# A change to a kernel

A Trainium2 kernel in raw Bass. Each change is traced through the code before it is run; then its result is given, and at the end why.

## The inputs

From the reference program:

~~~python
kernel_name = 'mk_seq_postln_d2_jaxref_r8_7d7fcf'
~~~

The reference program's inputs, by name, type and shape:

~~~text
L0_attn_x: float32 [8, 256, 128]
L0_attn_Wq: float32 [128, 128]
L0_attn_bq: float32 [128]
L0_attn_Wk: float32 [128, 128]
L0_attn_bk: float32 [128]
L0_attn_Wv: float32 [128, 128]
L0_attn_bv: float32 [128]
L0_attn_Wo: float32 [128, 128]
L0_attn_bo: float32 [128]
L0_ffn_Ws: float32 [128, 8]
L0_ffn_bs: float32 [8]
L0_ffn_W1: float32 [8, 128, 512]
L0_ffn_b1: float32 [8, 512]
L0_ffn_W2: float32 [8, 512, 128]
L0_ffn_b2: float32 [8, 128]
L1_attn_Wq: float32 [128, 128]
L1_attn_bq: float32 [128]
L1_attn_Wl: float32 [128, 32]
L1_attn_bl: float32 [32]
L1_attn_Wk: float32 [32, 128]
L1_attn_bk: float32 [128]
L1_attn_Wv: float32 [32, 128]
L1_attn_bv: float32 [128]
L1_attn_Wo: float32 [128, 128]
L1_attn_bo: float32 [128]
L1_ffn_keys: float32 [16, 128]
L1_ffn_w1: float32 [16, 512, 128]
L1_ffn_b1: float32 [16, 512]
L1_ffn_w2: float32 [16, 128, 512]
L1_ffn_b2: float32 [16, 128]
L1_ffn_rw: float32 [16, 128]
L1_ffn_rb: float32 [16]
~~~

## The kernel

This version passes the check below. Parts that the changes do not touch are left out, as marked.

~~~python
from contextlib import ExitStack
import numpy as np
import concourse.bass as bass
from concourse import mybir
F32 = mybir.dt.float32
F16 = mybir.dt.float16
BF16 = mybir.dt.bfloat16
I32 = mybir.dt.int32
ALU = mybir.AluOpType
ACT = mybir.ActivationFunctionType
AX = mybir.AxisListType
P = 128
TOK = 2048
# ... lines 14 to 22 left out
SCALE = float(np.float32(1.0) / np.sqrt(np.float32(HD)))
EPS = 1e-5
E0, E1 = 8, 16
F = 512
NF = F // P
CAP = TOK // E0
TOPK = 4
LAT = 32
CH = 512
NROWS = [E0 * NT, E1 * NT]
KT = [n // P for n in NROWS]
NJT = [E0 * CAP // P, TOK * TOPK // P + E1]
DUMMY = TOK
# ... lines 36 to 42 stand in the diff
            12: [12], 13: [13], 14: [14], 15: [15]}.get(u, [])
def soft_units_alone(u):
    return soft_units(2) + soft_units(3) if u == 1 else soft_units(u + 2) if u > 1 else []
def program(nc, d):
    ctx = ExitStack()
    with ctx:
        def sb(name, shape, dt=F32):
            return ctx.enter_context(nc.sbuf_tensor(name, shape, dt))
        def sem(name):
            return ctx.enter_context(nc.semaphore(name))
        ident = sb("ident", [P, P])
# ... lines 54 to 57 left out
        bits = sb("bits", [P, NBITS // 2 * 4], I32)
# ... lines 59 to 82 left out
        XT = sb("XT", [P, TOK])
# ... lines 84 to 92 left out
        rt1 = sb("rt1", [P, 2, 2 * P])
# ... lines 94 to 115 left out
        eqb = sb("eqb", [P, NT, E0], BF16)
# ... lines 117 to 119 left out
        cnt = sb("cnt", [P, E0], BF16)
# ... lines 121 to 128 left out
        thr = sb("thr", [P, 1])
        thr_wide = sb("thr_wide", [P, P])
        cand = sb("cand", [P, 4])
        need = sb("need", [P, E0])
# ... lines 133 to 144 stand in the diff
        slice_of = [Y[:, :, :], XB[:, :, :]] + [Wflat[:, TOK * i:TOK * (i + 1)].rearrange("p (t c) -> p t c", c=P)
                                                for i in range(2)]
        triX = sb("triX", [P, P + 1], BF16)
        triC = sb("triC", [P, P + 1], BF16)
        same_e = sb("same_e", [P, P], BF16)
        before = sb("before", [P, P], BF16)
# ... lines 151 to 154 left out
        dtok = sb("dtok", [P, 2])
        dexp = sb("dexp", [P, 2, P], F16)
        slot_in = sb("slot_in", [P, P], F16)
        tile_at = sb("tile_at", [P, NJT[1]])
        slot_at = sb("slot_at", [P, NJT[1]])
        pcol = sb("pcol", [P, 4])
        selz = sb("selz", [P, 1 + E1 * NT], BF16)
        nrow = sb("nrow", [P, 2], BF16)
        padi = sb("padi", [P, 2], I32)
        padf = sb("padf", [P, 2])
        padb = sb("padb", [P, 2], BF16)
        lo = sb("lo", [P, 2])
        padp = sb("padp", [P, 2])
# ... lines 168 to 184 stand in the diff
        consts_in = sem("consts_in")
        weights_in = sem("weights_in")
        first_in = sem("first_in")
        x_in = sem("x_in")
# ... lines 189 to 252 left out
        w_in = sem("w_in")
# ... lines 254 to 256 left out
        ne_done = sem("ne_done")
        pad_ready = sem("pad_ready")
        lo_done = sem("lo_done")
        indj_ready = sem("indj_ready")
        ej_done = sem("ej_done")
        ej_ready = sem("ej_ready")
        scratch_in = sem("scratch_in")
        xs_in = [sem("xs_in0"), sem("xs_in1")]
        even_back = sem("even_back")
        odd_back = [sem(f"odd_back{i}") for i in range(4)]
        ind_ready = sem("ind_ready")
# ... lines 268 to 274 stand in the diff
        slice_back = [sem(f"slice_back{i}") for i in range(4)]
        pair_ready = sem("pair_ready")
        slot_open = sem("slot_open")
        tp_done = sem("tp_done")
        xsT_ready = sem("xsT_ready")
        h_done = sem("h_done")
        gelu_done = sem("gelu_done")
# ... lines 282 to 288 stand in the diff
            return (qk, rt1)[par] if lay == 1 else qk
        def st_bank(b, v):
            return bank[(STB + S1B)[v % 4] if last_batch(b) else STB[v % 2]]
        def last_batch(b):
            return isinstance(b, int) and b == NB - 1
        def proj_bank(b, t):
            return bank[2 * b + t if isinstance(b, int) and b < 2 else M5]
        def latent_bank(b):
            return bank[OTB if isinstance(b, int) and b == 1 else M5]
        xs = [d["xs0"], d["xs1"]]
        sums_d = [d["sum00"], d["sum01"]]
        def wait_for(engine, semaphore, value):
            if not (isinstance(value, int) and value <= 0):
# ... lines 302 to 321 stand in the diff
            engine.wait_ge(xn_dve, NT // 2 * n)
            engine.wait_ge(xn_act, NT // 2 * n)
        def is_tile(lay, j):
            return not isinstance(j, int) or 0 <= j < NJT[lay]
        block = ctx.enter_context(nc.Block())
        v4 = lambda t: t[:, :, :].rearrange("p t (h x) -> p t h x", x=HD)
        def rope(engine, lay, b, par):
            g = b + NB * lay
            engine.wait_ge(qkv_ready, 2 * g + 2)
            n = 2 * P // HD
            cos = ropec[:, :, :].unsqueeze(2).to_broadcast([P, 2, n, HD])
            sin = ropes[:, :, :].unsqueeze(2).to_broadcast([P, 2, n, HD])
            hh = HD // 2
            if not isinstance(b, int) or b > 0:
                engine.wait_ge(aug_ready, g)
            for t in range(2):
                engine.tensor_tensor(v4(rt1)[:, t], v4(qk)[:, t], cos[:, t], ALU.mult).then_inc(rope_step, 1)
                engine.tensor_tensor(v4(rt2)[:, t, :, 0:hh], v4(qk)[:, t, :, hh:HD], sin[:, t, :, 0:hh],
                                        ALU.mult).then_inc(rope_step, 1)
                engine.tensor_tensor(v4(rt2)[:, t, :, hh:HD], v4(qk)[:, t, :, 0:hh], sin[:, t, :, hh:HD],
                                        ALU.mult).then_inc(rope_step, 1)
            engine.wait_ge(rope_step, 7 * g + 6)
            engine.tensor_tensor(rt1[:, :, :], rt1[:, :, :], rt2[:, :, :], ALU.add).then_inc(rope_step, 1)
        def build_aug(engine, lay, b, par):
            g = b + NB * lay
            if isinstance(b, int) and b == 1:
                engine.wait_ge(aug_ready, g)
            if lay == 0:
                engine.wait_ge(rope_step, 7 * g + 7)
            else:
                engine.wait_ge(qkv_ready, 2 * g + 2)
            if not (isinstance(b, int) and g < 2):
                engine.wait_ge(tq2_done, 2 * (g - 1))
# ... lines 355 to 357 left out
            for t in range(2):
# ... lines 359 to 362 left out
                if t == 0:
                    engine.tensor_tensor(qout, qin, one, ALU.mult).then_inc(split_step, 1)
                else:
                    engine.tensor_scalar(qout, qin, 1.0, None, ALU.mult).then_inc(split_step, 1)
                engine.tensor_scalar(kout, kin, 1.0, None, ALU.mult).then_inc(split_step, 1)
            engine.memset(A[:, :, 0:H, NROW:NROW + 2], 0.0)
            engine.wait_ge(split_step, 4 * g + 4)
# ... lines 370 to 376 left out
        def _(sp):
            sp.dma_start(XT[:, 0:2 * L], d["xT"][:, 0:2 * L]).then_inc(first_in, 16)
            for n, dst in (("wqkv0", wqkv0), ("braw", braw), ("c_ident", ident), ("c_ropec", ropec),
                           ("c_ropes", ropes), ("c_ident_h", ident_h)):
                sp.dma_start(dst[:], d[n]).then_inc(first_in, 16)
            sp.dma_start(X[:, :, :], d["x"].rearrange("(t p) c -> p t c", p=P)).then_inc(x_in, 16)
            sp.dma_start(XT[:, 2 * L:TOK], d["xT"][:, 2 * L:TOK]).then_inc(x_in, 16)
            for lay in range(2):
                sp.dma_start(bo[lay][:, :], d[f"bo{lay}"].to_broadcast([P, P])).then_inc(weights_in, 16)
                sp.dma_start(wo[lay][:, :], d[f"wo{lay}"]).then_inc(weights_in, 16)
            for dst, src in ((wq1, "wq1"), (wl1, "wl1"), (bl1, "bl1"), (wkv1, "wkv1"), (ws0, "ws0"),
                             (keysT, "keysT"), (rwT, "rwT"), (b2[0], "b2_0"), (b2[1], "b2_1")):
                sp.dma_start(dst[:], d[src]).then_inc(weights_in, 16)
            sp.dma_start(bs0[:, :], d["bs0"].to_broadcast([P, E0])).then_inc(weights_in, 16)
            sp.dma_start(rb[:, :], d["rb"].to_broadcast([P, E1])).then_inc(weights_in, 16)
            for n, dst in (("tri", tri), ("bits", bits), ("triX", triX), ("triC", triC), ("same_e", same_e),
                           ("same_col", same_col), ("before", before), ("pad_before", pad_before), ("first_row", first_row),
                           ("shift", shift), ("cross", cross), ("dtok", dtok), ("dexp", dexp), ("slot_in", slot_in),
                           ("tile_at", tile_at), ("slot_at", slot_at), ("pcol", pcol), ("row_base", row_base)):
                sp.dma_start(dst[:], d["c_" + n]).then_inc(consts_in, 16)
            def expert_weights(lay, e):
                src1 = d[f"w1_{lay}"][bass.ds(e, 1), :, :].rearrange("a p f -> p (a f)")
                src2 = d[f"b1_{lay}"][bass.ds(e, 1), :, :].rearrange("a p f -> p (a f)")
                src3 = d[f"w2_{lay}"][bass.ds(e, 1), :, :].rearrange("a (t p) c -> p (a t) c", p=P)
                at = bass.ds(e, 1)
                sp.dma_start(W[:, at, 0:WB].rearrange("p a f -> p (a f)"), src1).then_inc(w_in, 16)
                sp.dma_start(W[:, at, WB:W2AT].rearrange("p a f -> p (a f)"), src2).then_inc(w_in, 16)
                sp.dma_start(W[:, at, W2AT:WROW].rearrange("p a (t c) -> p (a t) c", c=P), src3).then_inc(w_in, 16)
            def batch_in(lay, b, slot):
                g = b + NB * lay
                if not (isinstance(b, int) and g < 4):
                    sp.wait_ge(proj_done, 2 * (g - 1))
                sp.dma_start(xr[:, slot, :], XT[:, bass.ds(b * L, L)]).then_inc(xr_ready[slot], 16)
            def batches_in(lay):
                n = (E0, E1)[lay] // (NB // 2)
# ... lines 412 to 414 left out
                    expert_weights(lay, e)
                with sp.Fori(2, NB // 2) as bh:
                    batch_in(lay, 2 * bh, 0)
# ... lines 418 to 423 stand in the diff
                normalised(sp, 2 * lay + 1)
                sp.dma_start(tiles(xs[lay][0:TOK, 0:P]), X[:, :, :]).then_inc(xs_in[lay], 16)
                sp.wait_ge(gate_ready, lay + 1)
                if lay == 1:
# ... lines 428 to 433 stand in the diff
                        sp.dma_start(Y[:, :, :], tiles(sums_d[0][0:TOK, :])).then_inc(even_back, 16)
                for c in range(4):
                    at = slice(4 * c, 4 * c + 4)
                    if lay == 0:
                        sp.dma_start(XB[:, at, :], tiles(sums_d[1][CH * c:CH * c + CH, :])).then_inc(odd_back[c], 16)
                    else:
                        for k in range(TOPK):
                            rows = TOK * k + CH * c
                            sp.dma_start(slice_of[k][:, at, :],
                                         tiles(d["parts"][rows:rows + CH, :])).then_inc(slice_back[c], 16)
            sp.wait_ge(x_in, 32)
            batches_in(0)
            sp.wait_ge(zeroed, 2)
            sp.dma_start(xs[0][TOK:ROWS, :], zero[:, 0:P + E0]).then_inc(scratch_in, 16)
            sp.dma_start(xs[1][TOK:TOK + 4 * P, :], d["c_blank"]).then_inc(scratch_in, 16)
            for par in range(2):
                sp.dma_start(sums_d[par].rearrange("(t p) c -> p t c", p=P),
                             zero[:, 0:P].unsqueeze(1).to_broadcast([P, NT + 1, P])).then_inc(scratch_in, 16)
            tokens_out(0)
            sp.wait_ge(xt_act, 4)
            sp.wait_ge(xt_dve, 4)
# ... lines 455 to 457 left out
            for xn, at in ((xn_dve, slice(0, NT // 2)), (xn_act, slice(NT // 2, NT))):
                sp.wait_ge(xn, NT // 2 * 4)
                sp.dma_start(out_v[:, at, :], X[:, at, :]).then_inc(out_done, 16)
            sp.wait_ge(out_done, 32)
        @block.gpsimd
        def _(pool):
# ... lines 464 to 475 left out
            def build_vaug(lay, b, par):
                g = b + NB * lay
                if isinstance(b, int) and b == 0:
                    pool.wait_ge(qkv_ready, 2 * g + 2)
                if not (isinstance(b, int) and g < 2):
                    pool.wait_ge(av_done, 4 * (g - 1))
                v = vraw[par][:, :, :].rearrange("p t (h x) -> p t h x", x=HD)
                one = ones[:, 0:HD].unsqueeze(1).unsqueeze(1).to_broadcast([P, 2, H, HD])
                nc.gpsimd.tensor_tensor(vaug[par][:, :, :, 0:HD], v, one, ALU.mult).then_inc(vaug_ready, 1)
            def stream_and_bias(lay):
                nc.gpsimd.tensor_tensor(XB[:, :, :], X[:, :, :], bo[lay][:, :].unsqueeze(1).to_broadcast([P, NT, P]),
                                        ALU.add).then_inc(xb_ready, 1)
            def pool_iteration(lay, i, par):
                build_vaug(lay, i, par)
                if not (isinstance(i, int) and i > NB - 2):
                    build_aug(pool, lay, i + 1, 1 - par)
                if lay == 0 and not (isinstance(i, int) and i > NB - 3):
                    rope(pool, lay, i + 2, par)
            def gather(lay, q):
                wide = P + (E0, 2 * E1)[lay]
                nc.gpsimd.indirect_dma_start(xg[:, q, 0:wide], None, xs[lay],
# ... lines 497 to 527 stand in the diff
                nc.gpsimd.tensor_scalar(cum[0][:, :, Z:Z + E1],
                                        selz[:, 1:1 + E1 * NT].rearrange("p (e t) -> p t e", t=NT), float(TOK), None,
                                        ALU.mult).then_inc(rank_step, 1)
                for n in range(4):
                    a, sh = n % 2, 1 << n
                    pool.wait_ge(rank_step, n + 1)
                    nc.gpsimd.tensor_tensor(cum[1 - a][:, :, Z:Z + E1], cum[a][:, :, Z:Z + E1],
                                            cum[a][:, :, Z - sh:Z + E1 - sh], ALU.add).then_inc(rank_step, 1)
                pool.wait_ge(rank_step, 5)
                nc.gpsimd.tensor_tensor(dest, cum[0][:, :, Z:Z + E1],
                                        row_base[:, :].unsqueeze(2).to_broadcast([P, NT, E1]),
                                        ALU.add).then_inc(rank_step, 1)
            def choices_joined():
                for c in range(4):
                    at = slice(4 * c, 4 * c + 4)
                    pool.wait_ge(slice_back[c], 64)
                    nc.gpsimd.tensor_tensor(slice_of[2][:, at, :], slice_of[2][:, at, :], slice_of[3][:, at, :],
                                            ALU.add).then_inc(pair_ready, 1)
            pool.wait_ge(first_in, 16 * N_FIRST)
            for lay in range(2):
# ... lines 548 to 564 left out
                if lay == 1:
                    normalised(pool, 3)
                    nc.gpsimd.tensor_tensor(xsq[:, :, :], X[:, :, :], X[:, :, :], ALU.mult).then_inc(xsq_ready, 1)
# ... lines 568 to 575 left out
        def _(pe):
# ... lines 577 to 700 left out
            def front_proj(lay, b, par, t):
# ... lines 702 to 709 left out
                tok = stream(b, par, P * t, P)
# ... lines 711 to 761 left out
            def gate_bias(lay, E):
                pe.wait_ge(gate_ready, lay + 1)
                for c in range(4):
                    for t in range(4):
                        last = nc.tensor.transpose(bank[c][0:E, P * t:P * t + P], gate[:, 4 * c + t, 0:E], ident[:, :])
# ... lines 767 to 773 left out
            def slot_table(lay):
                K = KT[lay]
                pe.wait_ge(sel_ready, lay + 1)
                for k in range(K):
                    nc.tensor.matmul(bank[4 + k][:, 0:P + 1], selz[:, 1 + P * k:1 + P * k + P], triX[:, :], start=True,
                                     stop=False)
                    last = nc.tensor.matmul(bank[4 + k][:, 0:P + 1], selz[:, P * k:P * k + P], triC[:, :],
# ... lines 781 to 788 stand in the diff
                    nc.tensor.matmul(bank[6][:, at], pad_before[:, :], padb[:, k:k + 1], start=False, stop=(k == 0))
                    if k == 1:
                        nc.tensor.matmul(bank[6][:, at], ones_b[:, :], nrow[:, 0:1], start=False, stop=False)
                        nc.tensor.matmul(bank[6][:, at], first_row[:, :], padb[:, 0:1], start=False, stop=True)
                    at = slice(16 + k, 17 + k)
                    last = nc.tensor.matmul(bank[6][:, at], shift[:, :], padb[:, k:k + 1], start=True, stop=(k == 0))
# ... lines 795 to 839 stand in the diff
            pe.wait_ge(bias_step, 7)
            for lay in range(2):
                if lay == 1:
# ... lines 843 to 871 left out
                if lay == 0:
                    pe.wait_ge(prob_ready, 1)
                    nc.tensor.transpose(bank[4][:, 0:P], pr0, ident[:, :]).then_inc(prob_turned, 1)
# ... lines 875 to 879 left out
                    nc.tensor.transpose(bank[4][:, 0:P], thr_wide[:, :], ident[:, :]).then_inc(thr_turned, 1)
# ... lines 881 to 890 left out
                pe.wait_ge(w_in, 48 * (E0 + E1 * lay))
# ... lines 892 to 896 left out
        def _(act):
            def act_iteration(lay, i, par, mx_on, soft_on, front_on, tail_on):
                g = i + NB * lay
                nxt = 1 - par
                for u in range(16):
# ... lines 902 to 909 left out
                    if soft_on:
                        for v in soft_units(u):
# ... lines 912 to 915 left out
                            nc.scalar.activation(prob[:, v % 8, :, :], st_bank(i - 1, v)[:, :], ACT.Exp,
                                                 scale=SCALE).then_inc(exp_done, 1)
# ... lines 918 to 926 left out
                    if u == 7 and tail_on:
                        act.wait_ge(ox_done, g - 1)
                        nc.scalar.copy(oxT[:, :], bank[M7][:, 0:L]).then_inc(ox_ready, 1)
# ... lines 930 to 935 left out
            def ot_evac(lay, b, pair):
# ... lines 937 to 940 left out
                nc.scalar.copy(OT[:, pair, :, :], bank[OTB][:, :]).then_inc(ot_ready, 1)
            def lat_evac(b):
# ... lines 943 to 945 left out
                nc.scalar.activation(latT[0:LAT, :], latent_bank(b)[0:LAT, 0:L], ACT.Identity,
                                     bias=bl1[:, 0:1]).then_inc(lat_ready, 1)
# ... lines 948 to 958 left out
            def front_evac(lay, b, par, t):
# ... lines 960 to 964 left out
                if t == 0 and not (isinstance(b, int) and g < 2):
                    act.wait_ge(vaug_ready, g - 1)
                act.wait_ge(proj_done, 2 * g + t + 1)
                nc.scalar.copy(qk_of(lay, par)[:, t, :], proj_bank(b, t)[:, 0:2 * P])
                nc.scalar.copy(vraw[par][:, t, :], proj_bank(b, t)[:, 2 * P:3 * P]).then_inc(qkv_ready, 1)
            def std(n):
# ... lines 971 to 973 left out
                for t in range(NT // 2, NT):
                    nc.scalar.activation(X[:, t, :], Y[:, t, :], ACT.Identity, bias=nmr[:, t:t + 1],
                                         scale=rstd[:, t:t + 1]).then_inc(xn_act, 1)
            def turn_evac(n):
                for c in range(0, 4, 2):
                    act.wait_ge(xt_done, 4 * n + c + 1)
                    nc.scalar.copy(XT[:, CH * c:CH * c + CH], bank[c][:, :]).then_inc(xt_act, 1)
            def gates_evac(lay, E):
# ... lines 982 to 1012 stand in the diff
                    act.wait_ge(weights_in, 16 * N_WEIGHT)
                    lat_evac(0)
                front_evac(lay, 0, 0, 0)
# ... lines 1016 to 1024 left out
                with act.Fori(1, NB // 2 - 1) as ih:
# ... lines 1026 to 1037 left out
                act.wait_ge(w_in, 48 * (E0 + E1 * lay))
                act.wait_ge(ej_ready, lay + 1)
# ... lines 1040 to 1045 left out
        def _(dve):
            steps = [0]
            def step(ins):
                steps[0] += 1
                ins.then_inc(rstep, 1)
                dve.wait_ge(rstep, steps[0])
            def dve_iteration(lay, i, par, mx_on, soft_on, front_on, tail_on):
                g = i + NB * lay
                nxt = 1 - par
                for u in range(16):
# ... lines 1056 to 1063 left out
                    if u == 10 and tail_on:
                        dve.wait_ge(pj_done, g - 1)
                        at = bass.ds(2 * (i - 2), 2)
                        nc.vector.tensor_tensor(Y[:, at, :], bank[M7][:, 0:2 * P].rearrange("p (t c) -> p t c", t=2),
                                                XB[:, at, :], ALU.add).then_inc(y_ready, 1)
# ... lines 1069 to 1079 left out
                if mx_on:
                    dve.wait_ge(s1_used, 16 * g + 16)
                    nc.vector.tensor_scalar(mneg[:, :, :], mx[:, :, :], -1.0 / MUNIT, None, ALU.mult).then_inc(m_step, 1)
# ... lines 1083 to 1085 left out
                    nc.vector.tensor_tensor(aug[par][:, :, 0:H, NROW + 1], mneg[:, :, :], aug[par][:, :, 0:H, NROW],
                                            ALU.subtract).then_inc(m_ready, 1)
# ... lines 1088 to 1119 left out
            def layernorm(n, src):
# ... lines 1121 to 1134 left out
                for t in range(NT // 2):
                    nc.vector.tensor_scalar(X[:, t, :], src[:, t, :], rstd[:, t:t + 1], nmr[:, t:t + 1], ALU.mult,
                                            ALU.add).then_inc(xn_dve, 1)
            def turn_evac(n):
                for c in range(1, 4, 2):
                    dve.wait_ge(xt_done, 4 * n + c + 1)
                    nc.vector.tensor_copy(XT[:, CH * c:CH * c + CH], bank[c][:, :]).then_inc(xt_dve, 1)
            def bc(ap, E):
                return ap.unsqueeze(2).to_broadcast([P, NT, E])
            def select_first_layer():
# ... lines 1145 to 1151 left out
                nc.vector.tensor_tensor(lgv, lgv, bc(col[:, :], E), ALU.subtract).then_inc(lsh_ready, 1)
# ... lines 1153 to 1155 left out
                nc.vector.tensor_tensor(prv, prv, bc(col2[:, :], E), ALU.mult).then_inc(prob_ready, 1)
# ... lines 1157 to 1159 left out
                base = steps[0]
                with dve.Fori(0, NBITS // 2 // 3) as it:
                    for u in range(3):
# ... lines 1163 to 1173 left out
                        nc.vector.scalar_tensor_tensor(out=cand[:, 0:3], in0=bank[6][:, 0:3], scalar=float(CAP),
                                                       in1=cand[:, 0:3], op0=ALU.is_ge, op1=ALU.mult).then_inc(rstep, 1)
# ... lines 1176 to 1179 left out
                nc.vector.tensor_copy(thr_wide[:, :], thr[:, 0:1].to_broadcast([P, P])).then_inc(thr_ready, 1)
# ... lines 1181 to 1184 left out
                with nc.allow_low_precision(reason="counts up to 16"):
                    nc.vector.tensor_reduce(cnt[:, 0:E], by_e(gtm[:, :, 0:E]), AX.X, ALU.add).then_inc(cnt_ready, 1)
# ... lines 1187 to 1197 left out
                nc.vector.tensor_tensor(gv, gtm[:, :, 0:E], prv, ALU.mult).then_inc(gate_ready, 1)
            def select_second_layer():
# ... lines 1200 to 1210 left out
                nc.vector.tensor_tensor(lg[:, :, :], score[:, :, :], bc(top8[:, :, 0], E),
                                        ALU.subtract).then_inc(lsh_ready, 1)
# ... lines 1213 to 1225 left out
                step(nc.vector.tensor_tensor(gtm[:, :, :], gtm[:, :, :], eqm[:, :, :], ALU.add))
# ... lines 1227 to 1230 left out
                step(nc.vector.tensor_tensor(gtm[:, :, :], gtm[:, :, :], pr[:, :, :], ALU.mult))
                step(nc.vector.tensor_reduce(col2[:, :], gtm[:, :, :], AX.X, ALU.add))
                step(nc.vector.reciprocal(col2[:, :], col2[:, :]))
                nc.vector.tensor_tensor(gate[:, :, 0:E], gtm[:, :, :], bc(col2[:, :], E), ALU.mult).then_inc(gate_ready, 1)
            def sums(lay):
                dve.wait_ge(xs_in[lay], 32)
                for c in range(4):
                    dve.wait_ge(gb_done, 4 * lay + c + 1)
                    nc.vector.tensor_tensor(X[:, 4 * c:4 * c + 4, :], bank[c][:, :].rearrange("p (t c) -> p t c", c=P),
                                            X[:, 4 * c:4 * c + 4, :], ALU.add).then_inc(biased, 1)
                dve.wait_ge(biased, 4 * lay + 4)
            def slot_table(lay):
                K, J = KT[lay], NJT[lay]
                dve.wait_ge(rh_done, lay + 1)
# ... lines 1245 to 1251 stand in the diff
                nc.vector.tensor_copy(padb[:, 0:K], padi[:, 0:K]).then_inc(pad_ready, 1)
                dve.wait_ge(lo_done, lay + 1)
                nc.vector.tensor_copy(lo[:, 0:K], bank[6][:, 8:8 + K])
                step(nc.vector.tensor_copy(padp[:, 0:K], bank[6][:, 16:16 + K]))
                step(nc.vector.tensor_tensor(lom[:, 0:K, 0:J], lo[:, 0:K].unsqueeze(2).to_broadcast([P, K, J]),
                                             tile_at[:, 0:J].unsqueeze(1).to_broadcast([P, K, J]), ALU.subtract))
                nc.vector.tensor_scalar(indj[:, 0:K, 0:J], lom[:, 0:K, 0:J], 0.0, None, ALU.is_le).then_inc(indj_ready, 1)
# ... lines 1259 to 1310 stand in the diff
            nc.vector.memset(latT[LAT:LAT + 1, :], 1.0).then_inc(zeroed, 1)
            dve.wait_ge(first_in, 16 * N_FIRST)
            dve.wait_ge(zeroed, 2)
# ... lines 1314 to 1317 left out
            bias_next(nc.vector.tensor_tensor(brest[:, :], braw[:, :], bpart[0][:, :], ALU.subtract), 2)
            bias_next(nc.vector.tensor_copy(bpart[1][:, :], brest[:, :]), 3)
            bias_next(nc.vector.tensor_tensor(bpart[2][:, :], brest[:, :], bpart[1][:, :], ALU.subtract), 4)
            bias_next(nc.vector.tensor_scalar(brest[:, :], bpart[0][:, :], ident[0:3, 0:1], None, ALU.mult), 5)
            for r in range(1, 3):
                out = bsplit if r == 2 else brest
                bias_next(nc.vector.scalar_tensor_tensor(out=out[:, :], in0=bpart[r][:, :], scalar=ident[0:3, r:r + 1],
                                                         in1=brest[:, :], op0=ALU.mult, op1=ALU.add), 5 + r)
            for lay in range(2):
# ... lines 1327 to 1347 left out
                else:
                    nc.vector.tensor_tensor(ksq[:, :], keysT[:, :], keysT[:, :], ALU.mult).then_inc(wr_ready, 1)
                    nc.vector.scalar_tensor_tensor(out=wr1[:, :], in0=keysT[:, :], scalar=2.0, in1=rwT[:, :],
                                                   op0=ALU.mult, op1=ALU.add).then_inc(wr_ready, 1)
# ... lines 1352 to 1382 left out
def shape_constants():
# ... lines 1384 to 1386 left out
    lay = lambda a: np.ascontiguousarray(a.reshape(2, P, HD).transpose(1, 0, 2))
# ... lines 1388 to 1392 left out
    return {
# ... lines 1394 to 1399 left out
        "c_blank": np.concatenate([np.zeros((4 * P, P + E1)), np.tile(TOPK * TOK + np.arange(4 * P)[:, None], (1, E1))],
# ... lines 1401 to 1404 left out
        "c_bits": np.tile(bit[None, :], (P, 1)),
# ... lines 1406 to 1408 left out
def kernel(**inputs):
# ... lines 1410 to 1414 left out
    row = lambda v: v.reshape(1, -1)
# ... lines 1416 to 1454 left out
    d["parts"] = nc.dram_tensor("parts", (TOPK * TOK + 4 * P, P), F32, kind="Internal").ap()
# ... lines 1456 to 1459 left out
~~~

## The check

Each version is built for the chip and then run in the instruction-level simulator with its race detector on. The run must end, and the outputs must be finite and agree with the reference within bounds. A version can fail by a data race, a semaphore race, a deadlock, NaN or inf, wrong values, a read of memory that it has not written, or a refusal by the build. The simulator fills memory that was never written with NaN and refuses most reads of bytes that still belong to an earlier tile.

## Change 1, to the kernel above

~~~diff
--- before.py
+++ after.py
@@ -36,7 +36,8 @@
 ROWS = TOK + P
 WB, W2AT = F, F + NF
 WROW = W2AT + F
-AHEAD = 4
+FIRST, LAST = -6, 4
+PADT = 4
 NBITS = 30
 def soft_units(u):
     return {2: [0], 3: [1], 4: [2], 5: [3], 6: [4], 7: [5, 6], 8: [7], 9: [8], 10: [9], 11: [10, 11],
@@ -133,12 +134,12 @@
         gateT = XT[0:E1, :]
         W = sb("W", [P, E1, WROW])
         flat = prob[:, :, :, :].rearrange("p a b c -> p (a b c)")
-        cuts = np.cumsum([0, 4 * W2AT, 4 * (P + 2 * E1), 2 * NF * P])
+        cuts = np.cumsum([0, 4 * W2AT, 4 * (P + 2 * E1)])
         part = [flat[:, int(a):int(b)] for a, b in zip(cuts[:-1], cuts[1:])]
         wc = part[0].rearrange("p (s f) -> p s f", s=4)
         xg = part[1].rearrange("p (s c) -> p s c", s=4)
-        hid = part[2].rearrange("p (s f c) -> p s f c", s=2, f=NF)
-        xsT = rt1[:, :, 0:P]
+        hid = XT[:, :].rearrange("p (s f c) -> p s f c", s=4, f=NF)
+        xsT = rt1[:, :, :].rearrange("p a (b c) -> p (a b) c", c=P)
         yo = rt2[:, :, :].rearrange("p a (b c) -> p (a b) c", c=P)
         zero = sb("zero", [P, P + E1])
         Wflat = W[:, :, :].rearrange("p e r -> p (e r)")
@@ -168,17 +169,15 @@
         lom = sb("lom", [P, 2, NJT[1]])
         RH = sb("RH", [P, 2, P + 1], F16)
         indj = sb("indj", [P, 2, NJT[1]], F16)
-        ej_out = sb("ej_out", [P, NJT[1] + 4], I32)
-        ej_gate = sb("ej_gate", [P, NJT[1]], I32)
-        gcol = sb("gcol", [P, 4])
-        ej_in = sb("ej_in", [P, NJT[1] + 4], I32)
+        ej_tab = sb("ej_tab", [P, NJT[1] + 2 * PADT], I32)
+        gcol = sb("gcol", [P, 8])
         ind = sb("ind", [P, 2, 2, P], F16)
         hit = sb("hit", [P, 2, P])
         tok = sb("tok", [P, 2, 1])
         tpad = sb("tpad", [P, 2, 1])
         idx_all = sb("idx_all", [P, NJT[0]], I32)
         idx_g = sb("idx_g", [P, 4], I32)
-        idx_s = sb("idx_s", [P, 4], I32)
+        idx_s = sb("idx_s", [P, 8], I32)
         bank = [ctx.enter_context(nc.psum_tensor(f"bank{i}", [P, 512], F32)) for i in range(8)]
         half = [b[:, :].bitcast(F16) for b in bank]
         S1B, STB, OTB, M5, M6, M7 = (0, 1), (2, 3), 4, 5, 6, 7
@@ -268,7 +267,7 @@
         list_done = sem("list_done")
         lstep = sem("lstep")
         idx_ready = sem("idx_ready")
-        wc_ready = sem("wc_ready")
+        wc_in = [sem(f"wc_in{i}") for i in range(4)]
         gathered = [sem(f"gathered{i}") for i in range(4)]
         scattered = [sem(f"scattered{i}") for i in range(4)]
         rank_step = sem("rank_step")
@@ -282,7 +281,6 @@
         eo_done = sem("eo_done")
         yo_ready = sem("yo_ready")
         gcol_ready = sem("gcol_ready")
-        idx_s_ready = sem("idx_s_ready")
         out_done = sem("out_done")
         N_FIRST, N_CONST, N_WEIGHT = 7, 18, 15
         def qk_of(lay, par):
@@ -302,20 +300,24 @@
                 engine.wait_ge(semaphore, value)
         def slot_steps(lay, engine, step):
             J = NJT[lay]
-            for j in range(-AHEAD, 4):
-                step(j, j % 4)
-            with engine.Fori(0, (J - 8) // 8) as jh:
-                for s in range(8):
-                    step(8 * jh + 4 + s, s % 4)
-            for j in range(J - 4, J + 1):
-                step(j, j % 4)
-        def tile_expert(engine, lay, table, at, s, regs):
-            top = (E0, E1)[lay] - 1
-            if isinstance(at, int):
-                return engine.value_load(table[0:1, at:at + 1], min_val=0, max_val=top)
-            if s == 0:
-                engine.load(regs, table[0:1, bass.ds(at, 4)])
-            return engine.snap(regs[s], min_val=0, max_val=top)
+            n = (J - 10) // 8
+            for j in range(FIRST, 4):
+                step(j, j % 8)
+            if n:
+                with engine.Fori(0, n) as jh:
+                    for u in range(8):
+                        step(8 * jh + 4 + u, (4 + u) % 8)
+            for j in range(4 + 8 * n, J + LAST):
+                step(j, j % 8)
+        def tile_expert(engine, lay, j, by, s, regs):
+            if lay == 0:
+                return (j + by) // (CAP // P)
+            at = j + by + PADT
+            if isinstance(j, int):
+                return engine.value_load(ej_tab[0:1, at:at + 1], min_val=0, max_val=E1 - 1)
+            if s % 4 == 0:
+                engine.load(regs, ej_tab[0:1, bass.ds(at, 4)])
+            return engine.snap(regs[s % 4], min_val=0, max_val=E1 - 1)
         def landed(engine, kd, q):
             wait_for(engine, scattered[q], 4 * (kd - q) + 16)
         def normalised(engine, n):
@@ -418,6 +420,12 @@
                     batch_in(lay, 2 * bh + 1, 1)
                     for e in range(n):
                         expert_weights(lay, n * bh + e)
+            sp_experts = [sp.alloc_register(f"sp_expert{i}") for i in range(4)]
+            def expert_in(t, s):
+                e = tile_expert(sp, 1, t, 0, s, sp_experts)
+                if not (isinstance(t, int) and t < 4):
+                    sp.wait_ge(gelu_done, t + NJT[0] - 3)
+                sp.dma_start(wc[:, s, :], W[:, bass.ds(e, 1), 0:W2AT].rearrange("p a f -> p (a f)")).then_inc(wc_in[s], 16)
             def tokens_out(lay):
                 E = (E0, E1)[lay]
                 tiles = lambda ap: ap.rearrange("(t p) c -> p t c", p=P)
@@ -428,6 +436,16 @@
                     sp.wait_ge(rank_step, 6)
                     E = 2 * E1
                 sp.dma_start(tiles(xs[lay][0:TOK, P:P + E]), gate[:, :, 0:E]).then_inc(xs_in[lay], 16)
+                if lay == 1:
+                    sp.wait_ge(ej_ready, 2)
+                    sp.wait_ge(w_in, 48 * (E0 + E1))
+                    for t in range(4):
+                        expert_in(t, t)
+                    with sp.Fori(0, (NJT[1] - 8) // 4) as th:
+                        for u in range(4):
+                            expert_in(4 * th + 4 + u, u)
+                    for t in range(NJT[1] - 4, NJT[1]):
+                        expert_in(t, t % 4)
                 for q in (0, 2, 1, 3):
                     sp.wait_ge(scattered[q], 4 * (NJT[0] + NJT[1] * lay))
                     if lay == 0 and q == 2:
@@ -497,31 +515,25 @@
                                              bass.IndirectOffsetOnAxis(idx_g[:, q:q + 1], 0)
                                              ).then_inc(gathered[q], 16)
             def pool_slots(lay, j, s):
-                kd = j + NJT[0] * lay
-                q = (s - 1) % 4
-                if not (is_tile(lay, j - 1) or is_tile(lay, j + AHEAD)):
-                    return
-                if is_tile(lay, j + AHEAD):
-                    pool.wait_ge(idx_ready, kd + AHEAD + 1)
-                    if lay == 1:
+                k = j + NJT[0] * lay
+                if is_tile(lay, j + 4):
+                    pool.wait_ge(idx_ready, k + 5)
+                    pool.sem_inc(slot_open)
+                    gather(lay, s % 4)
+                if is_tile(lay, j - 4):
+                    pool.wait_ge(yo_ready, k - 3)
+                    if lay == 0:
+                        landed(pool, k - 6, (s - 6) % 4)
                         pool.sem_inc(slot_open)
-                        gather(lay, s)
-                if is_tile(lay, j - 1):
-                    pool.wait_ge(yo_ready, kd)
-                    pool.wait_ge(idx_s_ready, kd)
-                    if lay == 0:
-                        landed(pool, kd - 3, (s - 3) % 4)
-                if lay == 0 or is_tile(lay, j - 1):
-                    pool.sem_inc(slot_open)
-                if lay == 0 and is_tile(lay, j + AHEAD):
-                    gather(lay, s)
-                if is_tile(lay, j - 1):
-                    row = bass.IndirectOffsetOnAxis(idx_s[:, q:q + 1], 0)
-                    if lay == 0:
-                        nc.gpsimd.indirect_dma_start(sums_d[(s - 1) % 2], row, yo[:, q, :], None,
-                                                     compute_op=ALU.add).then_inc(scattered[q], 16)
+                        nc.gpsimd.indirect_dma_start(sums_d[s % 2],
+                                                     bass.IndirectOffsetOnAxis(idx_all[:, j - 4:j - 3], 0),
+                                                     yo[:, s % 4, :], None,
+                                                     compute_op=ALU.add).then_inc(scattered[s % 4], 16)
                     else:
-                        nc.gpsimd.indirect_dma_start(d["parts"], row, yo[:, q, :], None).then_inc(scattered[q], 16)
+                        q = (s - 4) % 8
+                        pool.sem_inc(slot_open)
+                        nc.gpsimd.indirect_dma_start(d["parts"], bass.IndirectOffsetOnAxis(idx_s[:, q:q + 1], 0),
+                                                     yo[:, s % 4, :], None).then_inc(scattered[s % 4], 16)
             def place_of_each_choice():
                 Z = E1 // 2
                 pool.wait_ge(sel_ready, 2)
@@ -781,8 +793,13 @@
                                             start=False, stop=True)
                 last.then_inc(rh_done, 1)
                 pe.wait_ge(nrow_ready, lay + 1)
+                if lay == 0:
+                    nc.tensor.matmul(bank[6][:, 8:9], before[:, :], nrow[:, 0:1], start=True,
+                                     stop=True).then_inc(lo_done, 1)
+                    pe.wait_ge(ej_ready, 1)
+                    return
                 nc.tensor.matmul(bank[6][:, 0:K], same_e[:, :], nrow[:, 0:K], start=True, stop=True).then_inc(ne_done, 1)
-                pe.wait_ge(pad_ready, lay + 1)
+                pe.wait_ge(pad_ready, 1)
                 for k in range(K):
                     at = slice(8 + k, 9 + k)
                     nc.tensor.matmul(bank[6][:, at], before[:, :], nrow[:, k:k + 1], start=True, stop=False)
@@ -795,45 +812,49 @@
                     if k == 1:
                         last = nc.tensor.matmul(bank[6][:, at], cross[:, :], padb[:, 0:1], start=False, stop=True)
                 last.then_inc(lo_done, 1)
-                pe.wait_ge(indj_ready, lay + 1)
+                pe.wait_ge(indj_ready, 1)
                 for k in range(K):
                     last = nc.tensor.matmul(bank[6][:, P:P + NJT[lay]], dexp[:, k, :], indj[:, k, 0:NJT[lay]],
                                             start=(k == 0), stop=(k == K - 1))
                 last.then_inc(ej_done, 1)
-                pe.wait_ge(ej_ready, lay + 1)
+                pe.wait_ge(ej_ready, 2)
             pe_experts = [pe.alloc_register(f"pe_expert{i}") for i in range(4)]
+            def slot_bank(base, q):
+                return bank[base + q % 2][:, P * (q // 2):P * (q // 2) + P]
             def pe_slots(lay, j, s):
-                kd = j + NJT[0] * lay
-                if is_tile(lay, j + 1):
-                    q = (s + 1) % 4
-                    pe.wait_ge(gathered[q], 4 * (kd + 1 - q) + 16)
-                    wait_for(pe, xsT_ready, kd)
-                    nc.tensor.transpose(bank[(s + 1) % 2][:, 0:P], xg[:, q, 0:P], ident[:, :]).then_inc(tp_done, 1)
+                k = j + NJT[0] * lay
+                if is_tile(lay, j + 2):
+                    q = (s + 2) % 4
+                    pe.wait_ge(gathered[q], 4 * (k + 2 - q) + 16)
+                    wait_for(pe, xsT_ready, k - 1)
+                    nc.tensor.transpose(slot_bank(0, q), xg[:, q, 0:P], ident[:, :]).then_inc(tp_done, 1)
                 if is_tile(lay, j):
-                    pe.wait_ge(xsT_ready, kd + 1)
-                    pe.wait_ge(wc_ready, kd + 1)
-                    wait_for(pe, gelu_done, kd - 1)
+                    pe.wait_ge(xsT_ready, k + 1)
+                    if lay == 1:
+                        pe.wait_ge(wc_in[s % 4], 4 * (j - s % 4) + 16)
+                    wait_for(pe, gelu_done, k - 1)
                     for f in range(NF):
-                        last = nc.tensor.matmul(bank[2 + s % 2][:, P * f:P * f + P], wc[:, s, P * f:P * f + P],
-                                                xsT[:, s % 2, :], start=True, stop=True)
+                        w1 = wc[:, s % 4, P * f:P * f + P] if lay else W[:, j // (CAP // P), P * f:P * f + P]
+                        last = nc.tensor.matmul(bank[2 + s % 2][:, P * f:P * f + P], w1, xsT[:, s % 4, :],
+                                                start=True, stop=True)
                     last.then_inc(h_done, 1)
-                if is_tile(lay, j + AHEAD):
-                    q = (s + AHEAD) % 2
-                    pe.wait_ge(ind_ready, kd + AHEAD + 1)
-                    wait_for(pe, idx_ready, kd + AHEAD - 1)
-                    for k in range(KT[lay]):
-                        last = nc.tensor.matmul(bank[6 + q][:, 0:P + 1], ind[:, q, k, :], RH[:, k, :], start=(k == 0),
-                                                stop=(k == KT[lay] - 1))
+                if is_tile(lay, j + 5):
+                    q = (s + 5) % 2
+                    pe.wait_ge(ind_ready, k + 6)
+                    wait_for(pe, idx_ready, k + 4)
+                    for c in range(KT[lay]):
+                        last = nc.tensor.matmul(bank[4 + q][:, 0:P + 1], ind[:, q, c, :], RH[:, c, :], start=(c == 0),
+                                                stop=(c == KT[lay] - 1))
                     last.then_inc(list_done, 1)
-                if is_tile(lay, j - 1):
-                    q = (s - 1) % 2
-                    e = tile_expert(pe, lay, ej_out, j, s, pe_experts)
-                    pe.wait_ge(gelu_done, kd)
-                    wait_for(pe, yo_ready, kd - 2)
+                if is_tile(lay, j - 2):
+                    q = (s - 2) % 4
+                    e = tile_expert(pe, lay, j, -2, s, pe_experts)
+                    pe.wait_ge(gelu_done, k - 1)
+                    wait_for(pe, yo_ready, k - 5)
                     for f in range(NF):
-                        last = nc.tensor.matmul(bank[4 + q][:, 0:P], hid[:, q, f, :],
-                                                W[:, bass.ds(e, 1), W2AT + P * f:W2AT + P * f + P],
-                                                start=(f == 0), stop=(f == NF - 1))
+                        at = slice(W2AT + P * f, W2AT + P * f + P)
+                        w2 = W[:, bass.ds(e, 1), at] if lay else W[:, e, at]
+                        last = nc.tensor.matmul(slot_bank(6, q), hid[:, q, f, :], w2, start=(f == 0), stop=(f == NF - 1))
                     last.then_inc(eo_done, 1)
             pe.wait_ge(first_in, 16 * N_FIRST)
             pe.wait_ge(zeroed, 2)
@@ -982,31 +1003,29 @@
                 for c in range(4):
                     act.wait_ge(gt_done, 4 * lay + c + 1)
                     nc.scalar.copy(gateT[0:E, CH * c:CH * c + CH], bank[c][0:E, :]).then_inc(gt_ready, 1)
-            act_experts = [act.alloc_register(f"act_expert{i}") for i in range(4)]
             def act_slots(lay, j, s):
-                kd = j + NJT[0] * lay
-                if is_tile(lay, j + 1):
-                    act.wait_ge(tp_done, kd + 2)
-                    wait_for(act, h_done, kd)
-                    nc.scalar.copy(xsT[:, (s + 1) % 2, :], bank[(s + 1) % 2][:, 0:P]).then_inc(xsT_ready, 1)
+                k = j + NJT[0] * lay
+                if is_tile(lay, j + 2):
+                    q = (s + 2) % 4
+                    act.wait_ge(tp_done, k + 3)
+                    wait_for(act, h_done, k - 1)
+                    nc.scalar.copy(xsT[:, q, :], bank[q % 2][:, P * (q // 2):P * (q // 2) + P]).then_inc(xsT_ready, 1)
                 if is_tile(lay, j):
-                    act.wait_ge(h_done, kd + 1)
-                    wait_for(act, eo_done, kd - 1)
+                    q = s % 4
+                    act.wait_ge(h_done, k + 1)
+                    wait_for(act, eo_done, k - 3)
                     for f in range(NF):
-                        last = nc.scalar.activation(hid[:, s % 2, f, :], bank[2 + s % 2][:, P * f:P * f + P],
-                                                    (ACT.Gelu_apprx_tanh, ACT.Gelu)[lay],
-                                                    bias=wc[:, s, WB + f:WB + f + 1])
+                        b1 = wc[:, q, WB + f:WB + f + 1] if lay else W[:, j // (CAP // P), WB + f:WB + f + 1]
+                        last = nc.scalar.activation(hid[:, q, f, :], bank[2 + q % 2][:, P * f:P * f + P],
+                                                    (ACT.Gelu_apprx_tanh, ACT.Gelu)[lay], bias=b1)
                     last.then_inc(gelu_done, 1)
-                if is_tile(lay, j - 1):
-                    q = (s - 1) % 4
-                    act.wait_ge(gcol_ready, kd)
-                    landed(act, kd - 5, q)
-                    act.wait_ge(eo_done, kd)
-                    nc.scalar.activation(yo[:, q, :], bank[4 + q % 2][:, 0:P], ACT.Copy,
-                                         scale=gcol[:, q:q + 1]).then_inc(yo_ready, 1)
-                if is_tile(lay, j + 2):
-                    e = tile_expert(act, lay, ej_in, j + 4, s, act_experts)
-                    nc.scalar.copy(wc[:, (s + 2) % 4, :], W[:, bass.ds(e, 1), 0:W2AT]).then_inc(wc_ready, 1)
+                if is_tile(lay, j - 3):
+                    q = (s - 3) % 4
+                    act.wait_ge(gcol_ready, k - 2)
+                    landed(act, k - 7, q)
+                    act.wait_ge(eo_done, k - 2)
+                    nc.scalar.activation(yo[:, q, :], bank[6 + q % 2][:, P * (q // 2):P * (q // 2) + P], ACT.Copy,
+                                         scale=gcol[:, (s - 3) % 8:(s - 3) % 8 + 1]).then_inc(yo_ready, 1)
             act.wait_ge(zeroed, 2)
             for lay in range(2):
                 if lay == 1:
@@ -1245,7 +1264,16 @@
                 for k in range(K):
                     last = nc.vector.tensor_copy(nrow[:, k:k + 1], bank[4 + k][:, P:P + 1])
                 last.then_inc(nrow_ready, 1)
-                dve.wait_ge(ne_done, lay + 1)
+                if lay == 0:
+                    nc.vector.tensor_copy(RH[:, 0, 0:P], bank[4][:, 0:P])
+                    nc.vector.tensor_copy(RH[:, 0, P:P + 1], dtok[:, 0:1])
+                    dve.wait_ge(lo_done, 1)
+                    step(nc.vector.tensor_copy(lo[:, 0:1], bank[6][:, 8:9]))
+                    nc.vector.tensor_tensor(lom[:, 0, 0:J], lo[:, 0:1].to_broadcast([P, J]), tile_at[:, 0:J],
+                                            ALU.subtract).then_inc(ej_ready, 1)
+                    dve.wait_ge(ej_ready, 1)
+                    return
+                dve.wait_ge(ne_done, 1)
                 step(nc.vector.tensor_scalar(padf[:, 0:K], bank[6][:, 0:K], -1.0, float(TOK), ALU.mult, ALU.add))
                 step(nc.vector.tensor_copy(padi[:, 0:K], padf[:, 0:K]))
                 step(nc.vector.tensor_scalar(padi[:, 0:K], padi[:, 0:K], P - 1, None, ALU.bitwise_and))
@@ -1259,52 +1287,43 @@
                 for k in range(K):
                     nc.vector.tensor_scalar(RH[:, k, 0:P], bank[4 + k][:, 0:P], padp[:, k:k + 1], None, ALU.add)
                 step(nc.vector.tensor_copy(RH[:, 0:K, P], dtok[:, 0:K]))
-                dve.wait_ge(ej_done, lay + 1)
-                nc.vector.tensor_copy(ej_in[:, 2:2 + J], bank[6][:, P:P + J])
-                nc.vector.tensor_copy(ej_gate[:, 0:J], bank[6][:, P:P + J])
-                nc.vector.tensor_copy(ej_out[:, 1:1 + J], bank[6][:, P:P + J]).then_inc(ej_ready, 1)
-                dve.wait_ge(ej_ready, lay + 1)
+                dve.wait_ge(ej_done, 1)
+                nc.vector.tensor_copy(ej_tab[:, PADT:PADT + J], bank[6][:, P:P + J]).then_inc(ej_ready, 1)
+                dve.wait_ge(ej_ready, 2)
             dve_experts = [dve.alloc_register(f"dve_expert{i}") for i in range(4)]
             def dve_slots(lay, j, s):
-                kd = j + NJT[0] * lay
-                if is_tile(lay, j + AHEAD):
-                    q = (s + AHEAD) % 2
-                    wait_for(dve, list_done, kd + AHEAD - 1)
-                    for k in range(KT[lay]):
-                        last = nc.vector.tensor_scalar(ind[:, q, k, :], slot_in[:, :],
-                                                       lom[:, k, bass.ds(j + AHEAD, 1)], None, ALU.is_ge)
-                    last.then_inc(ind_ready, 1)
-                if is_tile(lay, j):
-                    e = tile_expert(dve, lay, ej_gate, j, s, dve_experts)
-                    dve.wait_ge(gathered[s], 4 * (kd - s) + 16)
-                    wait_for(dve, yo_ready, kd - 3)
-                    nc.vector.tensor_copy(gcol[:, s:s + 1], xg[:, s, bass.ds(e + P, 1)]).then_inc(gcol_ready, 1)
-                    if lay == 1:
-                        landed(dve, kd - 4, s)
-                        nc.vector.tensor_copy(idx_s[:, s:s + 1],
-                                              xg[:, s, bass.ds(e + P + E1, 1)]).then_inc(idx_s_ready, 1)
-                if is_tile(lay, j + AHEAD):
-                    q, at = (s + AHEAD) % 2, bass.ds(j + AHEAD, 1)
-                    pad_at = s if lay == 1 else 0
-                    k2 = 2 * (kd + AHEAD)
-                    dve.wait_ge(list_done, kd + AHEAD + 1)
-                    nc.vector.tensor_scalar(hit[:, q, :], bank[6 + q][:, 0:P], slot_at[:, at], bank[6 + q][:, P:P + 1],
+                k = j + NJT[0] * lay
+                if is_tile(lay, j + 4):
+                    q, at = s % 2, bass.ds(j + 4, 1)
+                    pad_at = s % 4 if lay == 1 else 0
+                    dve.wait_ge(list_done, k + 5)
+                    nc.vector.tensor_scalar(hit[:, q, :], bank[4 + q][:, 0:P], slot_at[:, at], bank[4 + q][:, P:P + 1],
                                             ALU.is_le, ALU.add, accum_out=tok[:, q, :]).then_inc(lstep, 1)
-                    dve.wait_ge(lstep, k2 + 1)
-                    if lay == 0 and is_tile(lay, j - 1):
-                        landed(dve, kd - 5, (s - 1) % 4)
+                    dve.wait_ge(lstep, 2 * (k + 4) + 1)
                     nc.vector.scalar_tensor_tensor(out=tpad[:, q, :], in0=tok[:, q, :], scalar=float(DUMMY),
-                                                   in1=pcol[:, pad_at:pad_at + 1], op0=ALU.is_ge, op1=ALU.mult).then_inc(lstep, 1)
-                    dve.wait_ge(lstep, k2 + 2)
+                                                   in1=pcol[:, pad_at:pad_at + 1], op0=ALU.is_ge,
+                                                   op1=ALU.mult).then_inc(lstep, 1)
+                    dve.wait_ge(lstep, 2 * (k + 4) + 2)
                     if lay == 0:
                         nc.vector.tensor_tensor(idx_all[:, at], tok[:, q, :], tpad[:, q, :], ALU.add)
-                    nc.vector.tensor_tensor(idx_g[:, (s + AHEAD) % 4:(s + AHEAD) % 4 + 1], tok[:, q, :], tpad[:, q, :],
+                    nc.vector.tensor_tensor(idx_g[:, s % 4:s % 4 + 1], tok[:, q, :], tpad[:, q, :],
                                             ALU.add).then_inc(idx_ready, 1)
-                if lay == 0 and is_tile(lay, j - 1):
-                    if not is_tile(lay, j + AHEAD):
-                        landed(dve, kd - 5, (s - 1) % 4)
-                    nc.vector.tensor_copy(idx_s[:, (s - 1) % 4:(s - 1) % 4 + 1],
-                                          idx_all[:, bass.ds(j - 1, 1)]).then_inc(idx_s_ready, 1)
+                if is_tile(lay, j + 6):
+                    q = s % 2
+                    wait_for(dve, list_done, k + 5)
+                    for c in range(KT[lay]):
+                        last = nc.vector.tensor_scalar(ind[:, q, c, :], slot_in[:, :],
+                                                       lom[:, c, bass.ds(j + 6, 1)], None, ALU.is_ge)
+                    last.then_inc(ind_ready, 1)
+                if is_tile(lay, j + 2):
+                    q, q8 = (s + 2) % 4, (s + 2) % 8
+                    e = tile_expert(dve, lay, j, 2, s, dve_experts)
+                    dve.wait_ge(gathered[q], 4 * (k + 2 - q) + 16)
+                    if lay == 1:
+                        landed(dve, k - 6, q)
+                        nc.vector.tensor_copy(idx_s[:, q8:q8 + 1], xg[:, q, bass.ds(e + P + E1, 1)])
+                    wait_for(dve, yo_ready, k - 5)
+                    nc.vector.tensor_copy(gcol[:, q8:q8 + 1], xg[:, q, bass.ds(e + P, 1)]).then_inc(gcol_ready, 1)
             nc.vector.memset(selz[:, 0:1], 0.0)
             for i in range(2):
                 nc.vector.memset(cum[i][:, :, 0:E1 // 2], 0.0)
~~~

### Trace

1. Hunks in order.
- Constants: `AHEAD` becomes `FIRST, LAST = -6, 4`, `PADT = 4`.
- `hid` moves into `XT` with 4 slots; `xsT` becomes 4 slots over all of `rt1`.
- `ej_tab` replaces three tables; `gcol` and `idx_s` get 8 columns.
- `wc_ready` becomes `wc_in[0..3]`; `idx_s_ready` is removed.
- `slot_steps`: new ranges, s is mod 8; `tile_expert` is static for layer 0.
- SP: `expert_in` copies `W` to `wc` by DMA in layer 1.
- `pool_slots`: gather j+4, scatter j-4.
- PE `slot_table`: layer-0 shortcut on `bank[6]`; waits become constants.
- `pe_slots`: transpose j+2 into `slot_bank(0,q)`, hidden j into banks 2/3, list j+5 into banks 4/5, output j-2 into `slot_bank(6,q)`.
- `act_slots`: copy j+2, gelu j, `yo` j-3.
- DVE `slot_table`: layer-0 shortcut, `ej_tab`.
- `dve_slots`: index j+4, `ind` j+6, `gcol`/`idx_s` j+2.

2. Loop counts. NT = 16 (TOK/P), NJT[0] = 8·256/128 = 16, NJT[1] = 64+16 = 80. Layer 0: n = 6//8 = 0, j runs -6..19 as Python ints, so `j // (CAP // P)` and `idx_all[:, j - 4:j - 3]` are static. Layer 1: n = 8, the loop covers j = 4..67, the tail 68..83. In the loop `is_tile` is always true; j+6 ≤ 73 and j-4 ≥ 0 are real tiles. All offsets are in range.

3. Shortcut semaphores. `ne_done`, `pad_ready`, `indj_ready`, `ej_done` now rise only in layer 1, and the printed waits are 1. `lo_done` and `ej_ready` rise in both layers, and `lay + 1` or 2 still matches. `rstep` is counted in Python. In layer 0 `lom` = `lo` − `tile_at` is written before `ej_ready`; `RH[:, 0, :]` is fully written earlier on DVE. These counts agree.

4. `ej_tab` indices. Written columns 4..83. PE static: at = j−2+4 with j ≥ 2 gives 4..; last j = 81 gives 83. PE loop: loads at s%4 == 0, j = 4: at 6..9; j = 64: 66..69. DVE j = 64: 70..73. SP: t = 4·th+4, columns 8..79, tail 80..83. No padding column is read.

5. PSUM banks, transposes. `slot_bank(0, q)` is `bank[q % 2]`, columns `P * (q // 2)`. Tiles T and T−2 therefore share one bank in different columns, all 128 partitions. With T = k+2, PE waits `wait_for(pe, xsT_ready, k - 1)` = T−3, meaning copies of tiles up to T−4 are done. That protects the columns, not the bank. The Trainium skill, PSUM — Partial Sum Buffer, states that two engines on one bank and quadrant collide even at disjoint columns. Question: is ACT's copy of tile T−2 ordered before PE's write of T?
- Middle trip: in step j−1 PE executed `pe.wait_ge(xsT_ready, k + 1)` for hidden tile j−1, value j: copies up to tile j−1 = T−3. The copy of tile T−2 = j is waited only later in step j, after the transpose.
- First trips, layer 0: j = −2 transposes tile 0 into bank 0, columns 0..127. j = −1, tile 1 into bank 1. j = 0, tile 2 into bank 0, columns 128..255, with `wait_for(pe, xsT_ready, -1)` skipped.
- ACT at j = −2 waits `tp_done` ≥ 1 and reads `bank[0][:, 0:128]`.

6. Could another chain order that copy before the transpose of tile 2? PE's waits before it in the slot steps: `gathered[0]` to `gathered[2]`, `ind_ready`, `idx_ready`. `gathered[2]` follows Pool's gather at j = −2, which waits `idx_ready` 3. DVE's index and `ind` steps wait `list_done`; DVE's j+2 block waits `gathered` and `yo_ready` at k−5 ≤ 0, skipped. Pool's scatter block starts at j = 4. None of these passes through ACT. In steady state, at j = 10 (T = 12), `ind_ready` 15 waited at j = 9 comes from DVE step 8, after `yo_ready` ≥ 2 from step 7: ACT step 4, far before the copy of tile 10 in ACT step 8. `gelu_done` at k−1 = 9 is ACT step 8's gelu, after that copy in ACT's order, but PE waits it in step 10 after the transpose; in step 9 it waited only 8, ACT step 7. The PE write and the ACT read of bank 0 are unordered on every trip. The old code waited `xsT_ready` kd for T = kd+1, which covered T−2 in the same bank.

7. PSUM banks, outputs. Tile U = j−2 goes to `bank[6 + q % 2]`; U−2 shares the bank. PE waits `yo_ready` k−5 = U−3, covering tiles up to U−4. ACT reads tile U−2 = j−4 in its step j−1, after that step's gelu. PE in step j has seen `gelu_done` k−1 (ACT step j−2) and `xsT_ready` k+1 (ACT step j−2). At j = 4: PE writes tile 2 to bank 6, columns 128..255, wait value −1 skipped, while ACT step 3 reads tile 0 from bank 6, columns 0..127. A second unordered same-bank pair. The `start=True` clear touches bits only, and each group is closed before the next begins, so values are not overwritten by it.

8. Banks 2/3 and 4/5. Hidden j waits `gelu_done` k−1, covering tile j−2, the previous user of the bank. List tile L = j+5 waits `idx_ready` k+4 = L−1, covering L−2; `idx_ready` follows the `hit` read through `lstep`. Closed by those lines.

9. `xg` reuse. Gather T overwrites slot T%4, read by the transpose, the `gcol` copy and, in layer 1, the `idx_s` copy of T−4. `idx_ready` T+1 comes from DVE step T−4, after `list_done` T+1 from PE step T−5, which follows the transpose of T−4 in PE step T−6. DVE's copy of T−4 lies in its step T−6, two `lstep` waits earlier. Ordered.

10. `wc`. `expert_in(t)` waits `gelu_done` t+16−3, i.e. layer-1 tile t−4 finished, whose gelu waited `h_done`. `wc_in[s]` starts at 0 in layer 1; at j = 5 the wait is 4·4+16 = 32, the second DMA on slot 1. One DMA per semaphore in flight. ACT's bias read follows `h_done`, which follows `wc_in`. `w_in` 48·24 is waited first.

11. `idx_s` without its semaphore. The copy precedes the `gcol` copy on DVE; `gcol_ready` → `yo_ready` → Pool's scatter. Overwrite of tile T's column: `landed(dve, k - 6, q)` with T−8 = k−6, slot q matches. `gcol` reuse waits `yo_ready` k−5 = T−7, covering T−8. Both hold.

12. `hid` in `XT`, 4·4·128 = 2048 columns, overlaps `gateT = XT[0:E1, :]`. `hid` slot reuse waits `eo_done` k−3, covering tile j−4. The order of PE's `gateT` reads against the slot phase lies in lines that are left out.

13. Deadlock check. PE step j needs `ind_ready` k+6 (DVE step j−1) and `gathered` for j+2 (Pool step j−2); DVE step j needs `list_done` k+5 (PE step j−1); Pool step j needs `yo_ready` k−3 (ACT step j−1). Every wait points to an earlier step or earlier in the same step. Scatter totals per slot stay 4·16 and 4·96.

14. Weighing. No build refusal or deadlock shows in the printed lines. First met, and present on every schedule as a missing ordering, is the bank 0 pair of step 5–6: transpose of tile 2 against ACT's copy of tile 0 in layer 0. The bank 6 pair follows at j = 4. The `gateT` overlap is only possible. The forecast is a data race by PSUM bank conflict.

Verdict before the run: it fails with a data race (chance of passing: 22 in 100).

### Result

The version failed with a data race.

~~~text
PsumBankConflict: PSUM bank conflict (core 0): PE WRITE(bank0) and the earlier Activation READ(bank0) both use PSUM bank 0, partitions 0-31, and nothing orders them: the earlier instruction is Activation instruction #245 and engine PE is only synchronized with Activation instructions through #244.
Prior Instruction I-6341 : ACT TensorCopy wait:S[tp_done]>=1 out=[dt.float32@rt1_set:[[512, 128], [1, 128]]] in=[dt.float32@bank0_set:[[512, 128], [1, 128]]]  update:S[xsT_ready]++1
Current Instruction I-2766 :  PE Matmult wait:S[gathered2]>=16 out=[dt.float32@bank0_set+128:[[512, 128], [1, 128]]] in=[dt.float32@ident_set:[[128, 128], [1, 128]], dt.float32@prob_set+2384:[[4096, 128], [1, 128]]] start_tensor_calc=True stop_tensor_calc=True is_transpose=True tile_size=(128, 128) tile_position=(0, 0)  update:S[tp_done]++1
~~~

## Trying a fix

Trace steps 5 and 6 found this fault. The PE write at `bank0_set+128`, behind `gathered2>=16`, is tile 2's transpose; Activation #245, waiting `tp_done>=1`, copies tile 0, while PE is synchronized only through #244. Waits must cover tile T-2, for step 7's banks 6 and 7 too.

~~~diff
--- before.py
+++ after.py
@@ -827,5 +827,5 @@
                     q = (s + 2) % 4
                     pe.wait_ge(gathered[q], 4 * (k + 2 - q) + 16)
-                    wait_for(pe, xsT_ready, k - 1)
+                    wait_for(pe, xsT_ready, k + 1)
                     nc.tensor.transpose(slot_bank(0, q), xg[:, q, 0:P], ident[:, :]).then_inc(tp_done, 1)
                 if is_tile(lay, j):
@@ -851,5 +851,5 @@
                     e = tile_expert(pe, lay, j, -2, s, pe_experts)
                     pe.wait_ge(gelu_done, k - 1)
-                    wait_for(pe, yo_ready, k - 5)
+                    wait_for(pe, yo_ready, k - 3)
                     for f in range(NF):
                         at = slice(W2AT + P * f, W2AT + P * f + P)
~~~

For transpose T = k+2, `xsT_ready` k+1 counts the copy of T-2; for output U = k-2, `yo_ready` k-3 counts the read of U-2. ACT makes these in steps j-2 and j-1, needing only earlier PE steps, so no deadlock cycle appears. Four-slot reuse stays covered by the stronger waits. The remaining risk is a fault hidden behind this one, such as `hid` over `gateT` or the SP copies into `wc`, where orderings rest on left-out lines. Chance of passing: 82 in 100.

The patched version passed the check.

The pass shows no conflict left on banks 0/1 or 6/7 in the simulator; the patched version was not run on a chip. The first wait orders the reported pair on bank 0, and the second orders the bank 6/7 pair that step 7 found in the code and no run reported. Neither adds more than sharing a bank requires. Given up is an overlap: PE may no longer write tile T while ACT's read of tile T−2 is outstanding, so the separate columns allow no extra overlap. No run tested either wait alone.

## Why change 1 failed

The rule is in the message and in the Trainium skill, PSUM — Partial Sum Buffer: two engines on one bank and quadrant collide even at disjoint columns. Where the two overlap on a chip, that page reports a collision error and wrong data for the reader, near the edge of the overlap even without the error.

The earlier kernel waited `xsT_ready` at `kd` for tile kd+1, and `yo_ready` at `kd - 2` for output tile kd−1; each covered the tile two back in that bank.

The trace in hindsight. The forecast of a data race was right, and steps 5 and 6 decided it. One count is false: step 9 puts DVE's `gcol` copy of tile T−4 two `lstep` waits before `idx_ready` T+1, but four lie between (two each in steps T−5 and T−4); the ordering that the step concludes holds. Step 7's bank 6 pair at j = 4 was never reported, since the check stopped earlier; in the patched version `yo_ready` at k−3 = 1 covers tile 0 before tile 2 is written. Step 12 rested on left-out lines; the patched version leaves `hid` in `XT`, and the simulator found no race with `gateT` there. The pass also agrees with steps 2–4, 8, 10, 11 and 13, in the simulator only.

To carry over. When a change packs several pipeline slots into one PSUM bank at different columns, check that accesses to one bank and 32-partition quadrant by different engines, reads and writes alike, are ordered, directly or through a chain of waits. Here that means each PE write against the last ACT read of the bank, not only of those columns. Evaluate the wait on the first trips, where a non-positive value is skipped.
